# A change to a kernel

A Trainium2 kernel in raw Bass. Each change is traced through the code before it is run; then its result is given, and at the end why.

## The inputs

The reference program's inputs, by name, type and shape:

~~~text
x: float32 [8, 256, 160]
ctx_2048: float32 [8, 512, 256]
L0_xattn_Wq: float32 [160, 160]
L0_xattn_Wk: float32 [160, 256]
L0_xattn_Wv: float32 [160, 256]
L0_xattn_Wk_ip: float32 [160, 256]
L0_xattn_Wv_ip: float32 [160, 256]
L0_xattn_Wo: float32 [160, 160]
L0_xattn_bo: float32 [160]
L1_xattn_a1_wq: float32 [160, 1280]
L1_xattn_a1_wk: float32 [160, 1280]
L1_xattn_a1_wv: float32 [160, 1280]
L1_xattn_a1_wo: float32 [1280, 160]
L1_xattn_a1_bo: float32 [160]
L1_xattn_a2_wq: float32 [160, 1280]
L1_xattn_a2_wk: float32 [256, 1280]
L1_xattn_a2_wv: float32 [256, 1280]
L1_xattn_a2_wo: float32 [1280, 160]
L1_xattn_a2_bo: float32 [160]
L1_xattn_ff_w1: float32 [160, 1280]
L1_xattn_ff_b1: float32 [1280]
L1_xattn_ff_w2: float32 [640, 160]
L1_xattn_ff_b2: float32 [160]
L1_xattn_ln1_g: float32 [160]
L1_xattn_ln1_b: float32 [160]
L1_xattn_ln2_g: float32 [160]
L1_xattn_ln2_b: float32 [160]
L1_xattn_ln3_g: float32 [160]
L1_xattn_ln3_b: float32 [160]
~~~

## The kernel

This version passes the check below. Parts that the changes do not touch are left out, as marked.

~~~python
import numpy as np
import concourse.bass as bass
from concourse import mybir
from contextlib import ExitStack
FP32 = mybir.dt.float32
FP32R = mybir.dt.float32r
BF16 = mybir.dt.bfloat16
ALU = mybir.AluOpType
ACT = mybir.ActivationFunctionType
AX = mybir.AxisListType
B, SQ, C = 8, 256, 160
SK, CC = 512, 256
TEXT = 77
HEADS = 20
D0 = C // HEADS
D1 = 64
INNER = HEADS * D1
FF = 4 * C
P = 128
QT = SQ // P
REST = C - P
EXT = 3 * REST
PAIRS = HEADS // 2
HALF = PAIRS // 2
DVE_PIECES, POOL_PIECES = (1, 2, 3, 5), (0, 4)
BUFS = 5
EPS = 1e-5
N_TERMS = [(0, 0, P), (1, 0, P), (0, 1, P), (2, 2, EXT)]
CTX_TERMS = [(0, 0, P), (1, 1, P), (2, 0, P), (3, 1, P), (0, 2, P), (1, 3, P)]
def wait(eng, sem, value):
    if isinstance(value, int) and value <= 0:
        return
    eng.wait_ge(sem, value)
def over_batches(eng, body):
    body(0)
    with eng.Fori(1, B - 1) as b:
        body(b)
    body(B - 1)
def is_last(b):
    return isinstance(b, int) and b == B - 1
class Weights:
    def __init__(self, nc, ctx, tag, raw, width, n_pieces, one_by_one):
        sem = lambda name: ctx.enter_context(nc.semaphore(f"{tag}_{name}"))
        self.nc, self.raw, self.width = nc, raw, width
        self.one_by_one, self.n_pieces = one_by_one, n_pieces
        self.loaded = [sem(f"loaded{k}") for k in range(n_pieces if one_by_one else 1)]
        self.rounded = sem("rounded")
        self.done = sem("w_done")
    def place(self, k, rows, cols):
        r0, r1 = rows
        return self.raw[r0:r1, k * self.width:k * self.width + cols]
    def load(self, sp, sources):
        for k, (src, rows) in enumerate(sources):
            arrived = self.loaded[k if self.one_by_one else 0]
            sp.dma_start(self.place(k, (0, rows), src.shape[1]), src).then_inc(arrived, 16)
    def high(self, act, pieces):
        for k, (src, rows, hi, _, _) in enumerate(pieces):
            if self.one_by_one:
                act.wait_ge(self.loaded[k], 16)
            elif k == 0:
                act.wait_ge(self.loaded[0], 16 * self.n_pieces)
            self.nc.scalar.activation(hi, self.place(k, (0, rows), src.shape[1]), ACT.Copy).then_inc(self.rounded, 1)
    def low(self, eng, tensor_tensor, pieces, which):
        for k in which:
            src, rows, hi, lo, lo_rows = pieces[k]
            eng.wait_ge(self.rounded, k + 1)
            minus = lo if lo_rows != (0, rows) else hi
            tensor_tensor(lo, self.place(k, lo_rows, src.shape[1]), minus.bitcast(FP32),
                          ALU.subtract).then_inc(self.done, 1)
def weight_sources(dram, ext_of, halves_of):
    out = []
    for name in ext_of:
        out += [(dram[name], P), (dram[name + "_ext"], EXT)]
    for name in halves_of:
        out += [(dram[name][half], P) for half in range(2)]
    return out
def n_weight_pieces(src_main, src_ext, slots):
    return [(src_main, P, slots[:, 0, :], slots[:, 1, :], (0, P)),
            (src_ext, EXT, slots[0:EXT, 2, :], slots[REST:2 * REST, 2, :], (REST, 2 * REST))]
class LayerNorm:
    def __init__(self, nc, ctx, tag, xs, ident, n_terms, gains, bias_rows, psum):
        sb = lambda name, shape, dt: ctx.enter_context(nc.sbuf_tensor(f"{tag}_{name}", shape, dt))
        sem = lambda name: ctx.enter_context(nc.semaphore(f"{tag}_{name}"))
# ... lines 84 to 103 left out
    def pool_setup(self, pool):
        self.nc.gpsimd.memset(self.half[:], -0.5).then_inc(self.half_set, 1)
        pool.wait_ge(self.half_set, 1)
    def dve_stats(self, dve, m):
        nc = self.nc
        for qt in range(QT):
            last = nc.vector.bn_stats(self.stats[:, qt], self.xs[:, m, qt])
        last.then_inc(self.stats_chain, 1)
        wait(dve, self.stats_chain, 2 * m + 1)
        nc.vector.memset(self.aggregated[:], 0.0)
        for qt in range(QT):
            last = nc.vector.bn_aggr(self.mv[:, qt], self.stats[:, qt])
        last.then_inc(self.stats_chain, 1)
        wait(dve, self.stats_chain, 2 * m + 2)
        nc.vector.tensor_scalar(self.var[:], self.mv[:, :, 1], EPS, None, ALU.add).then_inc(self.var_ready, 1)
    def pool_rstd(self, pool, m):
        pool.wait_ge(self.var_ready, m + 1)
        self.nc.gpsimd.tensor_tensor(self.rstd[:], self.var[:], self.half[:], ALU.pow).then_inc(self.rstd_ready, 1)
    def dve_xhat(self, dve, m):
        nc = self.nc
        dve.wait_ge(self.rstd_ready, m + 1)
        for qt in range(QT):
            scalars = (self.mv[:, qt, 0:1], self.rstd[:, qt:qt + 1])
            nc.vector.tensor_scalar(self.xhat[:, qt, 0:C], self.xs[:, m, qt], *scalars, ALU.subtract, ALU.mult)
            for r in range(1, 3):
                last = nc.vector.tensor_scalar(self.xhat[:, qt, P + r * REST:P + (r + 1) * REST],
                                               self.xs[:, m, qt, P:C], *scalars, ALU.subtract, ALU.mult)
        last.then_inc(self.xhat_ready, 1)
        dve.wait_ge(self.xhat_ready, m + 1)
        nc.vector.tensor_tensor(self.xs[:, m], self.xs[:, m], self.rows, ALU.add).then_inc(self.biased, 1)
    def pe_transpose(self, pe, m):
        nc = self.nc
        pe.wait_ge(self.xhat_ready, m + 1)
        for qt in range(QT):
            nc.tensor.transpose(self.psum[:, qt * P:(qt + 1) * P], self.xhat[:, qt, 0:P], self.ident)
        for qt in range(QT):
            last = nc.tensor.transpose(self.psum[0:EXT, SQ + qt * P:SQ + (qt + 1) * P],
                                       self.xhat[:, qt, P:P + EXT], self.ident)
        last.then_inc(self.t_ready, 1)
    def dve_n32(self, dve, m):
        nc = self.nc
        dve.wait_ge(self.t_ready, m + 1)
        g, gains = self.gains, nc.vector.tensor_scalar
        gains(self.n32[0][:], self.psum[:, 0:SQ], g[:, 0:1], g[:, 1:2], ALU.mult, ALU.add)
        gains(self.n32[1][:], self.psum[0:EXT, SQ:2 * SQ], g[0:EXT, 2:3], g[0:EXT, 3:4],
              ALU.mult, ALU.add).then_inc(self.n32_ready, 1)
    def act_hi(self, act, m):
        nc = self.nc
        act.wait_ge(self.n32_ready, m + 1)
        nc.scalar.activation(self.nt[:, 0], self.n32[0][:], ACT.Copy)
        nc.scalar.activation(self.nt[0:EXT, 2], self.n32[1][:], ACT.Copy).then_inc(self.n_hi, 1)
    def dve_lo(self, dve, m):
        nc = self.nc
        dve.wait_ge(self.n_hi, m + 1)
        nc.vector.tensor_tensor(self.nt[:, 1], self.n32[0][:], self.nt[:, 0].bitcast(FP32), ALU.subtract)
        lo = self.nt[2 * REST:EXT, 2]
        nc.vector.tensor_tensor(lo, self.n32[1][2 * REST:EXT], lo.bitcast(FP32),
                                ALU.subtract).then_inc(self.n_ready, 1)
def attention_layer(nc, tag, xs, ident, dram, ctx_t, raw, weights, load_next):
    cross = ctx_t is not None
    NK = SK if cross else SQ
    KT = NK // P
    KB = KT // 2
    NB = 2 * KB
    NS = 2 * QT if cross else 2
    KSLOTS = 4 if cross else 3
    K_TERMS = CTX_TERMS if cross else N_TERMS
    SCALE = float(D1) ** -0.5
    total = PAIRS * B
    with ExitStack() as ctx:
        sb = lambda name, shape, dt: ctx.enter_context(nc.sbuf_tensor(f"{tag}_{name}", shape, dt))
        ps = lambda name, shape: ctx.enter_context(nc.psum_tensor(f"{tag}_{name}", shape, FP32))
        sem = lambda name: ctx.enter_context(nc.semaphore(f"{tag}_{name}"))
        wq = sb("wq", [P, 3, INNER], FP32R)
        wk = sb("wk", [P, KSLOTS, INNER], FP32R)
        wv = sb("wv", [P, KSLOTS, INNER], FP32R)
        wo = sb("wo", [P, PAIRS, C], FP32)
        gains = sb("gains", [P, 4], FP32)
        bo_rows = sb("bo_rows", [P, QT, C], FP32)
        ones = sb("ones", [P, D1], FP32)
        nt = sb("nt", [P, 3, SQ], FP32R)
        q1 = sb("q1", [P, BUFS, 2, SQ], FP32R)
        k1 = sb("k1", [P, BUFS, 2, NK], FP32R)
        q2 = sb("q2", [P, BUFS, 2, SQ], FP32R)
        k2 = sb("k2", [P, BUFS, 2, NK], FP32R)
        v = sb("v", [P, KT, INNER], FP32)
        negmax = sb("negmax", [P, 2, QT, 2], FP32)
        recip = sb("recip", [P, SQ], FP32)
        if cross:
            cut = lambda start, size: raw[:, start:start + size]
            n_probs, n_ot, n_sum = 4 * KT * SQ, HALF * SQ, 4 * SQ
            probs = cut(0, n_probs).rearrange("p (b h k q) -> p b h k q", b=2, h=2, k=KT)
            ot = cut(n_probs, n_ot).rearrange("p (s q) -> p s q", s=HALF)
            key_sum = cut(n_probs + n_ot, n_sum).rearrange("p (b h q) -> p b h q", b=2, h=2)
            half_sum = cut(n_probs + n_ot + n_sum, n_sum).rearrange("p (h k q) -> p h k q", h=2, k=2)
        else:
            probs = sb("probs", [P, 2, 2, KT, SQ], FP32)[:]
            key_sum = sb("key_sum", [P, 2, 2, SQ], FP32)[:]
            ot = sb("ot", [P, HALF, SQ], FP32)[:]
        if cross:
            ct32 = sb("ct32", [P, 2, NK], FP32)
            ct = sb("ct", [P, 4, NK], FP32R)
        pa, pb, pv, py = (ps(name, [P, 512]) for name in ("pa", "pb", "pv", "py"))
        pscore = ps("pscore", [P, 2, 512])
        pst = ps("pst", [P, 2, 512])
        small_in, wo_in = sem("small_in"), sem("wo_in")
        q2_zeroed, k2_zeroed, ones_set = sem("q2_zeroed"), sem("k2_zeroed"), sem("ones_set")
        ctx_in, c_hi, c_ready = sem("ctx_in"), sem("c_hi"), sem("c_ready")
        q_ready, q_hi, q_copied, q_split = (sem(f"q_{s}") for s in ("ready", "hi", "copied", "split"))
        k_ready, k_hi, k_copied, k_split = (sem(f"k_{s}") for s in ("ready", "hi", "copied", "split"))
        v_ready, v_copied = sem("v_ready"), sem("v_copied")
        score_ready, max_done = sem("score_ready"), sem("max_done")
        max_turned, max_placed, rows_set = sem("max_turned"), sem("max_placed"), sem("rows_set")
        st_ready, exp_done = sem("st_ready"), sem("exp_done")
        half_done, sum_ready = sem("half_done"), sem("sum_ready")
        pv_done, recip_done, ot_ready = sem("pv_done"), sem("recip_done"), sem("ot_ready")
        y_ready, y_taken = sem("y_ready"), sem("y_taken")
        ln = LayerNorm(nc, ctx, f"{tag}_ln", xs, ident, nt, gains, bo_rows[:], py)
        pieces = n_weight_pieces(dram["wq"], dram["wq_ext"], wq)
        if cross:
            for w, src in ((wk, dram["wk"]), (wv, dram["wv"])):
                for half in range(2):
                    pieces.append((src[half], P, w[:, half, :], w[:, 2 + half, :], (0, P)))
        else:
            pieces += n_weight_pieces(dram["wk"], dram["wk_ext"], wk)
            pieces += n_weight_pieces(dram["wv"], dram["wv_ext"], wv)
        def runs(b, t, lag):
            return not isinstance(b, int) or 0 <= PAIRS * b + t - lag < total
        def tail(body):
            for t in range(PAIRS, PAIRS + 5):
                body(B - 1, t)
        def has_output(b, t):
            return t in (HALF + 4, PAIRS + 4) or (t == 4 and runs(b, t, PAIRS))
        def outputs(b, t):
            return 2 * b + {4: 0, HALF + 4: 1, PAIRS + 4: 2}[t]
        v_banks = [(pb, k_split, 2), (pa, q_split, 1)] if cross else [(pa, q_split, 1)]
        own = [slice(h * D1, (h + 1) * D1) for h in range(2)]
        other = [slice((1 - h) * D1, (2 - h) * D1) for h in range(2)]
        extra = [slice((1 - h) * D1, (1 - h) * D1 + 2) for h in range(2)]
        block = ctx.enter_context(nc.Block())
        @block.sync
        def _(sp):
            sp.dma_start(gains[:], dram["gains"]).then_inc(small_in, 16)
            sp.dma_start(bo_rows[:], dram["bo_rows"]).then_inc(small_in, 16)
            if cross:
                sp.dma_start(ct32[:], ctx_t[0]).then_inc(ctx_in, 16)
            sp.dma_start(wo[:], dram["wo"]).then_inc(wo_in, 16)
            if load_next:
                sp.wait_ge(weights.done, len(pieces))
                load_next(sp)
            if cross:
                with sp.Fori(1, B) as b:
                    sp.wait_ge(c_ready, b)
                    sp.dma_start(ct32[:], ctx_t[b]).then_inc(ctx_in, 16)
        @block.tensor
        def _(pe):
            mm = nc.tensor.matmul
            def score(b, t, i):
                g2, buf = PAIRS * b + t - 2, (t - 2) % BUFS
                if i % (NS // 2) == 0:
                    h = i // (NS // 2)
                    wait(pe, q_copied, 2 * g2 + h + 1)
                    wait(pe, k_copied, 2 * g2 + h + 1)
                    wait(pe, k_split, 2 * g2 + h + 1)
                wait(pe, max_done, NS * g2 + i - 1)
                if cross:
                    last = mm(pscore[:, i % 2, :], q1[:, buf, i // QT, (i % QT) * P:(i % QT + 1) * P],
                              k1[:, buf, i // QT, :], start=True, stop=True)
                else:
                    for qt in range(QT):
                        last = mm(pscore[:, i % 2, qt * NK:(qt + 1) * NK], q1[:, buf, i, qt * P:(qt + 1) * P],
                                  k1[:, buf, i, :], start=True, stop=True)
                last.then_inc(score_ready, 1)
            def turned_scores(b, t, n):
                g3, buf, h, kb = PAIRS * b + t - 3, (t - 3) % BUFS, n // KB, n % KB
                if n == 0:
                    wait(pe, max_placed, g3 + 1)
                    if isinstance(b, int) and b == 0 and t < BUFS + 3:
                        pe.wait_ge(q2_zeroed, 2)
                        pe.wait_ge(rows_set, t - 2)
                    wait(pe, q_split, g3 + 1)
                wait(pe, exp_done, NB * g3 + n - 1)
                for j in range(2):
                    out = pst[:, n % 2, j * SQ:(j + 1) * SQ]
                    kt = slice((2 * kb + j) * P, (2 * kb + j + 1) * P)
                    mm(out, k1[:, buf, h, kt], q1[:, buf, h, :], start=True, stop=False)
                    last = mm(out, k2[:, buf, h, kt], q2[:, buf, h, :], start=False, stop=True)
                last.then_inc(st_ready, 1)
            def queries(b, t):
                g = PAIRS * b + t
                if t == 0 and cross:
                    pe.wait_ge(ln.n_ready, b + 1)
                if t % 2 == 1:
                    pe.wait_ge(v_copied, KB * (HALF * b + t // 2 + 1))
                else:
                    wait(pe, q_split, g)
                for i, (ws, xs_, rows) in enumerate(N_TERMS):
                    last = mm(pa[:, 0:SQ], wq[0:rows, ws, t * P:(t + 1) * P], nt[0:rows, xs_, :],
                              start=i == 0, stop=i == len(N_TERMS) - 1)
                last.then_inc(q_ready, 1)
            def keys(b, t, part):
                g = PAIRS * b + t
                if part == 0:
                    if t == 0:
                        pe.wait_ge(c_ready if cross else ln.n_ready, b + 1)
                    wait(pe, k_split, 2 * g)
                    if cross and t % 2 == 1:
                        pe.wait_ge(v_copied, KB * (HALF * b + t // 2) + 1)
                half = len(K_TERMS) // 2
                for i in range(part * half, (part + 1) * half):
                    ws, xs_, rows = K_TERMS[i]
                    last = mm(pb[:, 0:NK], wk[0:rows, ws, t * P:(t + 1) * P], (ct if cross else nt)[0:rows, xs_, :],
                              start=i == 0, stop=i == len(K_TERMS) - 1)
                if part == 1:
                    last.then_inc(k_ready, 1)
            def values(b, t):
                g = PAIRS * b + t
                acts = ct if cross else nt
                for kb in range(KB):
                    bank, split, heads = v_banks[kb]
                    wait(pe, split, heads * (g + 1))
                    for j in range(2):
                        kt = 2 * kb + j
                        for i, (ws, xs_, rows) in enumerate(K_TERMS):
                            last = mm(bank[:, j * 256:(j + 1) * 256], acts[0:rows, xs_, kt * P:(kt + 1) * P],
                                      wv[0:rows, ws, t * P:t * P + 256], start=i == 0, stop=i == len(K_TERMS) - 1)
                    last.then_inc(v_ready, 1)
            def weighted_sums(b, t):
                g4, par, p = PAIRS * b + t - 4, (t - 4) % 2, (t - 4) % PAIRS
                wait(pe, ot_ready, g4)
                wait(pe, exp_done, NB * (g4 + 1))
                for kt in range(KT):
                    for h in range(2):
                        c0 = p * P + h * D1
                        mm(pv[own[h], 0:SQ], v[:, kt, c0:c0 + D1], probs[:, par, h, kt, :],
                           start=kt == 0, stop=kt == KT - 1)
                wait(pe, sum_ready, 2 * (g4 + 1))
                for h in range(2):
                    last = mm(pv[own[h], SQ:2 * SQ], ones[:], key_sum[:, par, h, :], start=True, stop=True)
                last.then_inc(pv_done, 1)
            def output(b, t):
                g = PAIRS * b + t
                wait(pe, ot_ready, g - 4)
                wait(pe, max_placed, min(g - 2, total) if isinstance(g, int) else g - 2)
                first = 0 if t == HALF + 4 else HALF
                for qt in range(QT):
                    for p in range(HALF):
                        last = mm(py[:, qt * C:(qt + 1) * C], ot[:, p, qt * P:(qt + 1) * P], wo[:, first + p, :],
                                  start=p == 0, stop=p == HALF - 1)
                last.then_inc(y_ready, 1)
            def step(b, t):
                g = PAIRS * b + t
                for n in range(NB):
                    if runs(b, t, 2):
                        score(b, t, n)
                    if runs(b, t, 0):
                        if n < NB // 2:
                            for part in range(2) if NB == 2 else (n,):
                                keys(b, t, part)
                        if n == NB // 2:
                            queries(b, t)
                    if runs(b, t, 3):
                        turned_scores(b, t, n)
                if has_output(b, t):
                    output(b, t)
                if runs(b, t, 4):
                    weighted_sums(b, t)
                if runs(b, t, 2):
                    wait(pe, max_done, NS * (g - 1))
                    if has_output(b, t):
                        pe.wait_ge(y_taken, outputs(b, t))
                    if runs(b, t, 0) and t == 7 and not is_last(b):
                        pe.wait_ge(ln.n32_ready, b + 2)
                    for qt in range(QT):
                        last = nc.tensor.transpose(py[0:2, qt * P:(qt + 1) * P], negmax[:, t % 2, qt, :], ident)
                    last.then_inc(max_turned, 1)
                if runs(b, t, 0) and t == 6 and not is_last(b):
                    pe.wait_ge(max_placed, g - 1)
                    ln.pe_transpose(pe, b + 1)
                if runs(b, t, 0) and t % 2 == 0:
                    values(b, t)
            ln.pe_transpose(pe, 0)
            pe.wait_ge(weights.done, len(pieces))
            pe.wait_ge(ones_set, 1)
            pe.wait_ge(wo_in, 16)
            over_batches(pe, lambda b: [step(b, t) for t in range(PAIRS)])
            tail(step)
        @block.scalar
        def _(act):
            def hi_ctx(m):
                act.wait_ge(ctx_in, 16 * (m + 1))
                nc.scalar.activation(ct[:, 0:2], ct32[:], ACT.Copy).then_inc(c_hi, 1)
            def exp(b, t, n):
                g3, par, h, kb = PAIRS * b + t - 3, (t - 3) % 2, n // KB, n % KB
                if n == 0:
                    wait(act, pv_done, g3 - 1)
                act.wait_ge(st_ready, NB * g3 + n + 1)
                nc.scalar.activation(probs[:, par, h, 2 * kb:2 * kb + 2, :],
                                     pst[:, n % 2, :].rearrange("p (k q) -> p k q", k=2),
                                     ACT.Exp, scale=SCALE).then_inc(exp_done, 1)
            def step(b, t):
                g, buf = PAIRS * b + t, t % BUFS
                if isinstance(b, int) and b == 0 and 1 <= t <= BUFS:
                    act.wait_ge(k2_zeroed, 2)
                    for h in range(2):
                        last = nc.scalar.activation(k2[extra[h], t - 1, h, :],
                                                    ident[0:2, h:h + 1].broadcast_to([2, NK]), ACT.Copy)
                    last.then_inc(rows_set, 1)
                k_at = NB // 2 - 1 if cross else -1
                for n in range(-1, NB):
                    if runs(b, t, 3) and n >= 0:
                        exp(b, t, n)
                    if runs(b, t, 0) and n == k_at:
                        act.wait_ge(k_ready, g + 1)
                        for h in range(2):
                            nc.scalar.activation(k2[own[h], buf, h, :], pb[own[h], 0:NK], ACT.Copy).then_inc(k_hi, 1)
                        for h in range(2):
                            act.wait_ge(k_hi, 2 * g + h + 1)
                            nc.scalar.activation(k1[own[h], buf, h, :], k2[own[h], buf, h, :].bitcast(FP32),
                                                 ACT.Copy).then_inc(k_copied, 1)
                if runs(b, t, 0) and t == PAIRS - 1 and cross and not is_last(b):
                    hi_ctx(b + 1)
                if runs(b, t, 0):
                    act.wait_ge(q_ready, g + 1)
                    for h in range(2):
                        nc.scalar.activation(q1[own[h], buf, h, :], pa[own[h], 0:SQ], ACT.Copy).then_inc(q_hi, 1)
                    if t == PAIRS - 1 and not is_last(b):
                        ln.act_hi(act, b + 1)
                if runs(b, t, 2):
                    act.wait_ge(max_turned, g - 1)
                    if isinstance(b, int) and b == 0 and t == 2:
                        act.wait_ge(q2_zeroed, 2)
                    for h in range(2):
                        last = nc.scalar.activation(q2[extra[h], (t - 2) % BUFS, h, :], py[0:2, 0:SQ], ACT.Copy)
                    last.then_inc(max_placed, 1)
                if runs(b, t, 0):
                    for h in range(2):
                        act.wait_ge(q_hi, 2 * g + h + 1)
                        nc.scalar.activation(q1[other[h], buf, h, :], q1[own[h], buf, h, :].bitcast(FP32),
                                             ACT.Copy).then_inc(q_copied, 1)
                if runs(b, t, 0):
                    if t % 2 == 0:
                        for kb in range(KB):
                            act.wait_ge(v_ready, KB * (HALF * b + t // 2) + kb + 1)
                            nc.scalar.activation(v[:, 2 * kb:2 * kb + 2, t * P:t * P + 256],
                                                 v_banks[kb][0][:].rearrange("p (k c) -> p k c", k=2),
                                                 ACT.Copy).then_inc(v_copied, 1)
            weights.high(act, pieces)
            ln.act_hi(act, 0)
            if cross:
                hi_ctx(0)
            over_batches(act, lambda b: [step(b, t) for t in range(PAIRS)])
            tail(step)
        @block.vector
        def _(dve):
            def lo_ctx(m):
                dve.wait_ge(c_hi, m + 1)
                nc.vector.tensor_tensor(ct[:, 2:4], ct32[:], ct[:, 0:2].bitcast(FP32),
                                        ALU.subtract).then_inc(c_ready, 1)
            def invert(half, g5):
                part = slice(half * SQ // 2, (half + 1) * SQ // 2)
                nc.vector.reciprocal(recip[:, part], pv[:, SQ + part.start:SQ + part.stop]).then_inc(recip_done, 1)
            def normalise(b, t):
                dve.wait_ge(recip_done, 2 * (PAIRS * b + t - 4))
                nc.vector.tensor_tensor(ot[:, (t - 5) % HALF, :], pv[:, 0:SQ], recip[:], ALU.mult).then_inc(ot_ready, 1)
            def key_low(b, t, h):
                if runs(b, t, 0):
                    dve.wait_ge(k_hi, 2 * (PAIRS * b + t) + h + 1)
                    nc.vector.tensor_tensor(k1[other[h], t % BUFS, h, :], pb[own[h], 0:NK],
                                            k2[own[h], t % BUFS, h, :].bitcast(FP32), ALU.subtract).then_inc(k_split, 1)
            def step(b, t):
                g, buf = PAIRS * b + t, t % BUFS
                if runs(b, t, 5):
                    g5, slot = g - 5, (t - 5) % HALF
                    if slot == 0:
                        wait(dve, y_ready, 2 * b + {0: -1, HALF: 0, PAIRS: 1}[t])
                    wait(dve, ot_ready, g5)
                    dve.wait_ge(pv_done, g5 + 1)
                    invert(0, g5)
                    if not cross:
                        invert(1, g5)
                        normalise(b, t)
                if t == 0 and cross and runs(b, t, 2):
                    ln.dve_lo(dve, b)
                if runs(b, t, 2):
                    g2, par = g - 2, t % 2
                    for i in range(NS):
                        dve.wait_ge(score_ready, NS * g2 + i + 1)
                        if cross:
                            h, qt = i // QT, i % QT
                            out, src = negmax[:, par, qt, h:h + 1], pscore[:, i % 2, :]
                        else:
                            out, src = negmax[:, par, :, i], pscore[:, i % 2, :].rearrange("p (q k) -> p q k", q=QT)
                        nc.vector.tensor_reduce(out, src, AX.X, ALU.max, negate=True).then_inc(max_done, 1)
                        if i == 1 and cross and runs(b, t, 5):
                            invert(1, g - 5)
                            normalise(b, t)
                        if cross and i >= 2:
                            key_low(b, t, i - 2)
                elif cross:
                    if runs(b, t, 5):
                        invert(1, g - 5)
                        normalise(b, t)
                    for h in range(2):
                        key_low(b, t, h)
                if not cross:
                    for h in range(2):
                        key_low(b, t, h)
                if t == PAIRS - 1 and cross and not is_last(b):
                    lo_ctx(b + 1)
                if runs(b, t, 0):
                    for h in range(2):
                        dve.wait_ge(q_hi, 2 * g + h + 1)
                        last = nc.vector.tensor_tensor(q2[own[h], buf, h, :], pa[own[h], 0:SQ],
                                                       q1[own[h], buf, h, :].bitcast(FP32), ALU.subtract)
                    last.then_inc(q_split, 1)
                if runs(b, t, 0) and t == PAIRS - 1 and not is_last(b) and not cross:
                    ln.dve_lo(dve, b + 1)
                if has_output(b, t):
                    m = b if t == HALF + 4 else (B - 1 if t >= PAIRS else b - 1)
                    dve.wait_ge(y_ready, outputs(b, t))
                    dve.wait_ge(ln.biased, m + 1)
                    nc.vector.tensor_tensor(xs[:, m], xs[:, m], py[:, 0:QT * C].rearrange("p (q c) -> p q c", q=QT),
                                            ALU.add).then_inc(y_taken, 1)
                if runs(b, t, 0) and not is_last(b):
                    if t == 2:
                        ln.dve_stats(dve, b + 1)
                    if t == 4:
                        ln.dve_xhat(dve, b + 1)
                    if t == 6:
                        ln.dve_n32(dve, b + 1)
            nc.vector.memset(ones[:], 1.0).then_inc(ones_set, 1)
            low = lambda which: weights.low(dve, nc.vector.tensor_tensor, pieces, which)
            ln.dve_stats(dve, 0)
            low(DVE_PIECES[:1])
            dve.wait_ge(small_in, 32)
            ln.dve_xhat(dve, 0)
            low(DVE_PIECES[1:2])
            ln.dve_n32(dve, 0)
            low(DVE_PIECES[2:])
            ln.dve_lo(dve, 0)
            if cross:
                lo_ctx(0)
            over_batches(dve, lambda b: [step(b, t) for t in range(PAIRS)])
# ... lines 548 to 550 left out
            def key_sums(b, t, h):
                g3, par = PAIRS * b + t - 3, (t - 3) % 2
                if h == 0:
                    wait(pool, pv_done, g3 - 1)
                pool.wait_ge(exp_done, NB * g3 + (h + 1) * KB)
                src = probs[:, par, h]
                if cross:
                    wait(pool, sum_ready, 2 * g3 + h)
                    nc.gpsimd.tensor_tensor(half_sum[:, h], src[:, 0:2], src[:, 2:4], ALU.add).then_inc(half_done, 1)
                    wait(pool, half_done, 2 * g3 + h + 1)
                    src = half_sum[:, h]
                nc.gpsimd.tensor_tensor(key_sum[:, par, h], src[:, 0], src[:, 1], ALU.add).then_inc(sum_ready, 1)
            def step(b, t):
                for h in range(2):
                    if runs(b, t, 3):
                        key_sums(b, t, h)
                if runs(b, t, 0) and t == 3 and not is_last(b):
                    ln.pool_rstd(pool, b + 1)
# ... lines 569 to 579 left out
GROUP = 4
GROUPS = HEADS // GROUP
ROWS = P // GROUP
def narrow_attention_layer(nc, tag, xs, ident, dram, x_t, ctx_t, weights, load_first, first_in, load_next):
    KT = SK // P
    NB = GROUP * KT // 2
    NS = GROUP * QT
    STEPS = 2 * GROUPS
    TURNS = B // 2
    SCALE = float(D0) ** -0.5
    total = GROUPS * B
    WIDE = GROUPS * P
    with ExitStack() as ctx:
        sb = lambda name, shape, dt: ctx.enter_context(nc.sbuf_tensor(f"{tag}_{name}", shape, dt))
        ps = lambda name, shape: ctx.enter_context(nc.psum_tensor(f"{tag}_{name}", shape, FP32))
        sem = lambda name: ctx.enter_context(nc.semaphore(f"{tag}_{name}"))
# ... lines 596 to 631 left out
        score_ready, max_done = sem("score_ready"), sem("max_done")
        max_turned, max_placed = sem("max_turned"), sem("max_placed")
        st_ready, exp_done = sem("st_ready"), sem("exp_done")
        pv_done, sums_copied, den_ready = sem("pv_done"), sem("sums_copied"), sem("den_ready")
# ... lines 636 to 641 left out
        def runs(a, t, lag):
            return not isinstance(a, int) or 0 <= STEPS * a + t - lag < total
        def turns(eng, step, lags):
            for t in range(STEPS):
                step(0, t)
            with eng.Fori(1, TURNS - 1) as a:
                for t in range(STEPS):
                    step(a, t)
            for t in range(STEPS + lags):
                step(TURNS - 1, t)
        def new_batch(a, t):
            if t % GROUPS != GROUPS - 1 or (isinstance(a, int) and STEPS * a + t >= total - 1):
                return None
            return 2 * a + t // GROUPS + 1
# ... lines 656 to 671 left out
        def _(pe):
            mm = nc.tensor.matmul
            def score(a, t, i):
                g1, buf, j, qt = STEPS * a + t - 1, (t - 1) % GROUPS, i // QT, i % QT
                if i == 0:
                    wait(pe, k4_ready, g1 + 1)
                if qt == 0:
                    wait(pe, qm_ready, GROUP * g1 + j + 1)
                wait(pe, max_done, NS * g1 + i - 1)
                mm(pscore[:, i % 2, :], qm[:, buf, j, qt * P:(qt + 1) * P], k4[:, buf, :],
                   start=True, stop=True).then_inc(score_ready, 1)
            def turned_scores(a, t, n):
                g2, buf, j, kb = STEPS * a + t - 2, (t - 2) % GROUPS, n // (KT // 2), n % (KT // 2)
                if kb == 0:
                    wait(pe, max_placed, GROUP * g2 + j + 1)
                wait(pe, exp_done, NB * g2 + n - 1)
                for i in range(2):
                    kt = 2 * kb + i
                    last = mm(pst[:, n % 2, i * SQ:(i + 1) * SQ], k4[:, buf, kt * P:(kt + 1) * P],
                              qm[:, buf, j, :], start=True, stop=True)
                last.then_inc(st_ready, 1)
            def project(out, w, rows_cols, acts, terms, which):
                for i in which:
                    ws, xs_, rows = terms[i]
                    last = mm(out, w[0:rows, ws, rows_cols], acts(xs_, rows), start=i == 0, stop=i == len(terms) - 1)
                return last
            def projections(a, t, n):
# ... lines 699 to 711 left out
                else:
                    if n == 2:
                        if u != 3:
                            wait(pe, k4_ready, g)
                        wait(pe, max_placed, GROUP * (g - 1))
                    last = project(pb[:], wk_ip, cols, lambda s, r: ct[0:r, s, :], CTX_TERMS,
                                   range(3 * n - 6, 3 * n - 3))
# ... lines 719 to 733 left out
            def step(a, t):
# ... lines 735 to 769 left out
                if runs(a, t, 0) and u == 2:
                    b = 2 * a + t // GROUPS
                    pe.wait_ge(q4_done, g + 1)
                    for kt in range(KT):
                        if kt == 1:
                            pe.wait_ge(max_placed, GROUP * g)
                        if kt >= 2:
                            pe.wait_ge(v_copied, KT * b + kt - 1)
# ... lines 778 to 787 left out
        def _(act):
            def hi_inputs(m, part):
                if part == 0:
                    act.wait_ge(x_in, 16 * (m + 1))
                    nc.scalar.activation(nt[:, 0], x32[:, 0], ACT.Copy)
                    nc.scalar.activation(nt[0:EXT, 2], x32[0:EXT, 1], ACT.Copy).then_inc(in_hi, 1)
                    return
                act.wait_ge(ctx_in, 16 * (m + 1))
                nc.scalar.activation(ct[:, part - 1], ct32[:, part - 1], ACT.Copy).then_inc(in_hi, 1)
            def exp(a, t, n):
                g2, par, j, kb = STEPS * a + t - 2, t % 2, n // (KT // 2), n % (KT // 2)
                if n == 0:
                    wait(act, pv_done, g2 - 1)
                act.wait_ge(st_ready, NB * g2 + n + 1)
                nc.scalar.activation(probs[:, par, j, 2 * kb:2 * kb + 2, :],
                                     pst[:, n % 2, :].rearrange("p (k q) -> p k q", k=2),
                                     ACT.Exp, scale=SCALE).then_inc(exp_done, 1)
            def masked_q(a, t, heads):
                act.wait_ge(q4_done, STEPS * a + t + 1)
                for j in heads:
                    nc.scalar.activation(qm[:, t % GROUPS, j, :], q4[:], ACT.Copy,
                                         scale=head_mask[j]).then_inc(qm_ready, 1)
            def step(a, t):
# ... lines 811 to 830 left out
                if runs(a, t, 1):
                    act.wait_ge(max_turned, g)
                    for j in range(GROUP):
                        rows = slice(j * ROWS, j * ROWS + 2)
                        nc.scalar.activation(qm[rows, (t - 1) % GROUPS, j, :], pb[rows, 0:SQ],
                                             ACT.Copy).then_inc(max_placed, 1)
                if runs(a, t, 3):
                    g3, par = g - 3, (t - 3) % 2
# ... lines 839 to 862 left out
            def lo_inputs(m, part):
                dve.wait_ge(in_hi, 3 * m + part + 1)
                minus = lambda out, x, hi: nc.vector.tensor_tensor(out, x, hi.bitcast(FP32), ALU.subtract)
                if part == 0:
                    minus(nt[:, 1], x32[:, 0], nt[:, 0])
                    minus(nt[2 * REST:EXT, 2], x32[2 * REST:EXT, 1], nt[2 * REST:EXT, 2])
                else:
                    last = minus(ct[:, 1 + part], ct32[:, part - 1], ct[:, part - 1])
                    if part == 2:
                        last.then_inc(in_ready, 1)
            def maximum(a, t, i):
                g1, par, j, qt = STEPS * a + t - 1, (t - 1) % 2, i // QT, i % QT
                dve.wait_ge(score_ready, NS * g1 + i + 1)
                for s, keys in enumerate((slice(0, TEXT), slice(TEXT, SK))):
                    last = nc.vector.tensor_reduce(negmax[:, par, qt, j, s:s + 1], pscore[:, i % 2, keys],
                                                   AX.X, ALU.max, negate=True)
                last.then_inc(max_done, 1)
            def invert(a, t, half):
                g4, part = STEPS * a + t - 4, slice(half * SQ // 2, (half + 1) * SQ // 2)
                if half == 0:
                    wait(dve, ot_ready, g4)
                    dve.wait_ge(den_ready, g4 + 1)
                nc.vector.reciprocal(recip[:, part], pd[:, part]).then_inc(recip_done, 1)
# ... lines 886 to 937 left out
        def _(pool):
            nc.gpsimd.memset(negmax[:], 0.0).then_inc(consts_set, 1)
            for vb in range(2):
                nc.gpsimd.memset(v[:, vb], 0.0).then_inc(v_cleared, 1)
def feed_forward_layer(nc, tag, xs, ident, dram, out, raw):
    FT = FF // P
    with ExitStack() as ctx:
        sb = lambda name, shape, dt: ctx.enter_context(nc.sbuf_tensor(f"{tag}_{name}", shape, dt))
        ps = lambda name, shape: ctx.enter_context(nc.psum_tensor(f"{tag}_{name}", shape, FP32))
        sem = lambda name: ctx.enter_context(nc.semaphore(f"{tag}_{name}"))
# ... lines 948 to 956 left out
        pt, py = ps("pt", [P, 512]), ps("py", [P, 512])
# ... lines 958 to 965 left out
        def _(sp):
            weights.load(sp, weight_sources(dram, ["w1"], []))
            for place, name in ((gains, "gains"), (b2_rows, "b2_rows"), (b1, "b1"), (w2, "w2")):
                sp.dma_start(place[:], dram[name]).then_inc(small_in, 16)
            with sp.Fori(0, B) as b:
                sp.wait_ge(y_taken, b + 1)
                sp.dma_start(out[b], xs[:, b]).then_inc(stored, 16)
            sp.wait_ge(stored, 16 * B)
# ... lines 974 to 1000 left out
        def _(act):
            def batch(b):
                for i in range(FT):
                    act.wait_ge(h_ready, FT * b + i + 1)
                    nc.scalar.activation(gate[:, i, :], ph[:, i, SQ:2 * SQ], ACT.Gelu,
                                         bias=b1[:, FT + i:FT + i + 1]).then_inc(gelu_done, 1)
                if not is_last(b):
                    ln.act_hi(act, b + 1)
            weights.high(act, pieces)
            act.wait_ge(small_in, 64)
            ln.act_hi(act, 0)
            over_batches(act, batch)
# ... lines 1013 to 1038 left out
        def _(pool):
            ln.pool_setup(pool)
            ln.pool_rstd(pool, 0)
            with pool.Fori(1, B) as b:
                ln.pool_rstd(pool, b)
def build(nc, t, out):
    with ExitStack() as ctx:
        xs = ctx.enter_context(nc.sbuf_tensor("xs", [P, B, QT, C], FP32))
        ident = ctx.enter_context(nc.sbuf_tensor("identity", [P, P], FP32))
        raw = ctx.enter_context(nc.sbuf_tensor("raw_weights", [P, 6 * INNER], FP32))
# ... lines 1049 to 1051 left out
        inputs_in = ctx.enter_context(nc.semaphore("inputs_in"))
        def load_first(sp):
            sp.dma_start(ident[:], t["ident"]).then_inc(inputs_in, 16)
            with sp.Fori(0, B) as b:
                sp.dma_start(xs[:, b], t["x"][b]).then_inc(inputs_in, 16)
# ... lines 1057 to 1100 left out
    def gains(n):
        g, b = inputs[f"L1_xattn_{n}_g"], inputs[f"L1_xattn_{n}_b"]
        out = np.zeros((P, 4), np.float32)
        out[:, 0], out[:, 1] = g[:P], b[:P]
        out[:EXT, 2], out[:EXT, 3] = np.concatenate([g[P:]] * 3), np.concatenate([b[P:]] * 3)
        return out
# ... lines 1107 to 1122 left out
def kernel(**inputs):
# ... lines 1124 to 1129 left out
    for key in laid_out(inputs):
        name = f"in_{key.replace('.', '_')}"
        a = arrays[name]
        ap = nc.dram_tensor(name, a.shape, mybir.dt.from_np(a.dtype), kind="ExternalInput").ap()
# ... lines 1134 to 1138 left out
    out = nc.dram_tensor("out", (B, P, QT, C), FP32, kind="ExternalOutput").ap()
# ... lines 1140 to 1143 left out
~~~

## The check

Each version is built for the chip and then run in the instruction-level simulator with its race detector on. The run must end, and the outputs must be finite and agree with the reference within bounds. A version can fail by a data race, a semaphore race, a deadlock, NaN or inf, wrong values, a read of memory that it has not written, or a refusal by the build. The simulator fills memory that was never written with NaN and refuses most reads of bytes that still belong to an earlier tile.

## Change 1, to the kernel above

~~~diff
--- before.py
+++ after.py
@@ -344,7 +344,7 @@
             def output(b, t):
                 g = PAIRS * b + t
                 wait(pe, ot_ready, g - 4)
-                wait(pe, max_placed, min(g - 2, total) if isinstance(g, int) else g - 2)
+                wait(pe, max_placed, g - 2)
                 first = 0 if t == HALF + 4 else HALF
                 for qt in range(QT):
                     for p in range(HALF):
~~~

### Trace

1. The single hunk is in `output(b, t)` on the tensor queue of `attention_layer`. It changes the value awaited on semaphore `max_placed` from `min(g - 2, total)` for an int `g` to plain `g - 2`. For a Fori `b` the value was already `g - 2`. Buffers involved by order: PSUM bank `py`, written by the output matmuls, and `q2` rows, written from `py[0:2, 0:SQ]`. No shape, slot, tag or operand changes.

2. Constants: `HEADS = 20`, so `PAIRS = 10`, `HALF = 5`; `B = 8`; `total = PAIRS * B = 80`.

3. Where `output` is called: `has_output` gives `t in (HALF + 4, PAIRS + 4)`, that is t = 9 and t = 14, or `t == 4 and runs(b, t, PAIRS)`. First trip, b = 0: t = 4 gives 0 + 4 - 10 = -6, not run; t = 9 gives g = 9, wait value 7, min(7, 80) = 7. Unchanged.

4. Middle trips, b in the Fori from 1 to 6: `isinstance(g, int)` is false if `b` is a register expression, and both versions give `g - 2`. Unchanged. For the numbers, b = 3, t = 4: g = 34, wait for 32.

5. Last batch, b = 7 as an int: t = 4 gives g = 74, wait 72; t = 9 gives g = 79, wait 77. Both are below 80, so unchanged. The tail, `for t in range(PAIRS, PAIRS + 5): body(B - 1, t)`, covers t = 10 to 14. `has_output(7, 14)` is true by `t in (HALF + 4, PAIRS + 4)`. There g = 70 + 14 = 84, and g - 2 = 82. Before the change the wait was min(82, 80) = 80; now it is 82.

6. Question: can `max_placed` reach 82? The printed increment in this layer is in the scalar step: `last.then_inc(max_placed, 1)`, under `if runs(b, t, 2)`, outside the h loop, so one per step. `runs(b, t, 2)` for an int b requires 0 <= 10b + t - 2 < 80. For b = 0 that holds at t = 2..9, 8 times. For b = 1..6 it always holds, 60 times. For b = 7 it holds at t = 0..9, 10 times, and in the tail at t = 10 (g - 2 = 78) and t = 11 (79), but not t = 12 (80). The sum is 8 + 60 + 10 + 2 = 80.

7. Question: does anything else raise this semaphore? `max_placed = sem("max_placed")` is made inside `attention_layer` with the prefix `f"{tag}_{name}"`. The narrow layer makes its own object with `max_turned, max_placed = sem("max_turned"), sem("max_placed")`, and its increments use that one. The LayerNorm object receives no reference to `max_placed` in its constructor call. The omitted lines 548 to 550 and 569 to 579 lie around the pool block; the printed scalar block alone places the maxima, and the other uses are waits. Could a leftover value from an earlier layer's run help? Other waits, such as `wait(pe, max_placed, g3 + 1)`, count from zero, so a start at 2 or more would already defeat them. The ceiling of 80 stands on the printed lines.

8. Question: does `wait` drop the value? It returns early only for an int `value <= 0`; 82 goes to `eng.wait_ge(sem, 82)`.

9. Consequence on the tensor queue: at t = 14 `step` first runs nothing for `runs(b, t, 2)` or `runs(b, t, 0)`, and `runs(7, 14, 3)` is 81 < 80, false. Then `output` waits `ot_ready >= 80`. That count is one per pair from `normalise`, the last at t = 14 on the vector queue (g5 = 79), which needs `pv_done >= 80`, given at tensor step t = 13. So that wait passes. The next wait, for 82, has no supplier left: the scalar queue's last increment was in its step t = 11.

10. The waiters behind it: the final output matmuls never issue, `y_ready` stays at 15, and the vector step t = 14 stands in `dve.wait_ge(y_ready, outputs(b, t))`, where `outputs(7, 14)` is 2 * 7 + 2 = 16. Neither queue leaves the Block.

11. Other faults: up to the stuck wait every awaited value equals the old one, so no order is lost and no race, bad value or unwritten read arises first. No operand is altered, so nothing new exists for the build to refuse as an illegal instruction.

12. Weighing: the wait for 82 against a ceiling of 80 is independent of schedule and comes in the tail of the first full attention layer to run. The forecast is a hang of the tensor queue at the last `output`, with the vector queue held behind it.

Verdict before the run: it deadlocks (chance of passing: 2 in 100).

### Result

The version deadlocked.

~~~text
DeadlockException: Deadlock detected!
simulate(): machine quiescent with 40 timeline(s) still parked — deadlock:
  The program has branches, so an instruction said to be still to come may never run.
  Core 0: PE is stuck at I-8126 (Matmult, kernel.py:351): a1_max_placed (Sem169) is 80 and must be >= 82. Everything found on this 
~~~

## Trying a fix

Step 9 found this fault: the first matmul of `output` is PE's stuck Matmult, and `a1_max_placed` rests at 80 below the 82 from `g - 2` at t = 14. The message is cut afterwards. A repair must ask no uncounted placement; PE already waited for 80 at t = 12.

~~~diff
--- before.py
+++ after.py
@@ -345,5 +345,6 @@
                 g = PAIRS * b + t
                 wait(pe, ot_ready, g - 4)
-                wait(pe, max_placed, g - 2)
+                if runs(b, t, 2):
+                    wait(pe, max_placed, g - 2)
                 first = 0 if t == HALF + 4 else HALF
                 for qt in range(QT):
~~~

The guard leaves the plain `g - 2` at t = 4 and t = 9, and in the `Fori`, where `runs` is true. At t = 14 it drops the impossible wait. The risk is an unordered write of `py`, but `turned_scores` at t = 12 waited on the same queue for `max_placed` 80, after the last read of `py[0:2, 0:SQ]`. No count changes, so a pass is very probable. Chance of passing: 96 in 100.

The patched version passed the check.

The pass confirms that the guard `runs(b, t, 2)` removes the unmeetable wait; that the other calls stay as they were follows from the code. The patched version was not run on a chip. The patch cures the fault. It gives up an unconditional wait in `output`: the last call now rests on the wait of `turned_scores` at t = 12, on the same queue. The cap stays removed, and the printed lines show no second place to mend.

## Why change 1 failed

The deciding rule, that a wait must not exceed the increments its semaphore can receive, follows from the code's counts. Before the change `min(g - 2, total)` kept the tail's wait within the 80 placements, one for each of the `total` pairs. The Trainium skill's page on debugging hangs names unsatisfiable semaphore waits as a cause of hangs, so a chip would hang as well; that is not run.

The trace in hindsight. The forecast of a deadlock was right. Step 6 decided it, with the ceiling on the placements; step 5 gave the awaited value. Step 7's doubt, that a left-out line or a leftover count might raise the semaphore, is settled by the value at which the run stood still. Step 12's "first full attention layer to run" rests on `build`, which is partly left out; the message names only the tag `a1`. The pass of the patched version agrees with step 11: it showed no other fault behind the hang.

To carry over. When a change can raise the value of a semaphore wait, find the largest value that any executed call awaits, the tail of a pipelined loop included, and compare it with all the increments that can reach the semaphore before that wait has passed.
